# A change to a kernel

A Trainium2 kernel in raw Bass. Each change is traced through the code before it is run; then its result is given, and at the end why.

## The kernel

This version passes the check below. Parts that the changes do not touch are left out, as marked.

~~~python
from contextlib import ExitStack
import numpy as np
import concourse.bass as bass
from concourse import mybir
F32 = mybir.dt.float32
BF16 = mybir.dt.bfloat16
I32 = mybir.dt.int32
U32 = mybir.dt.uint32
ALU = mybir.AluOpType
ACT = mybir.ActivationFunctionType
AX_X = mybir.AxisListType.X
P = 128
HEADS = 16
HD = 8
CLAMP = 10000.0
DECAY_RATE = 0.01 * 0.01
EPS = 1e-5
SCORE_LIMIT = 40.0
SUM_LIMIT = 1e16
NPART = 3
TERMS = NPART * NPART * HD
def shape_constants(S, D):
    pos = np.arange(S, dtype=np.float64) - S // 2
    rows = np.stack([np.exp(-DECAY_RATE * pos), np.exp(DECAY_RATE * pos)]).astype(np.float32)
    j, i = np.arange(P)[:, None].astype(np.float64), np.arange(P)[None, :].astype(np.float64)
    diag = np.exp(-2 * DECAY_RATE * np.maximum(j - i, 0.0))
    head_sum = np.zeros((P, 32))
    head_sum[np.arange(D), 2 * (np.arange(D) // (2 * HD)) + np.arange(D) % 2] = 1.0
    lane = np.tile(np.arange(8, dtype=np.float64), (P, 4))
    pack = np.concatenate([np.eye(P), diag, head_sum, lane, np.ones((P, 1))], axis=1).astype(np.float32)
    c = np.arange(2 * S - P, dtype=np.float64)[None, :]
    band = np.exp(-DECAY_RATE * np.abs(c - j - (S - P))).astype(np.float32)
    return rows, pack, band
def block_kernel(nc, x, Wq, Wk, Wv, Wo, Wd, Wuk, Wuv, Wr, fc1, fc2, gate_w, up_w, down_w,
                 decay_rows, const_pack, decay_band, out):
    B, S, D = x.shape
    L = Wd.shape[1]
    E, _, F2 = fc1.shape
    F = F2 // 2
    NT = S // P
    HALF = S // 2
    CT = HALF // P
    PAIRS = B * HEADS // 2
    PPB = HEADS // 2
    NCH = B * 2
    NE = E + gate_w.shape[1] // F
    SCALE = float(np.float32(1.0) / (np.sqrt(np.float32(D)) + np.float32(1e-8)))
    NORM_LIMIT = (SCORE_LIMIT / SCALE) ** 2
# ... lines 49 to 52 left out
    parts_dram = nc.dram_tensor("parts_dram", (2, NPART, B * P, 2 * S), BF16, kind="Internal").ap()
    raw_dram = nc.dram_tensor("raw_dram", (2, B * P, S), F32, kind="Internal").ap()
    with ExitStack() as ctx:
        def sb(name, shape, dt=F32):
            return ctx.enter_context(nc.sbuf_tensor(name, shape, dt))
        def sem(name):
            return ctx.enter_context(nc.semaphore(name))
# ... lines 60 to 62 left out
        qT = sb("qT", [P, B * S])
        kT = sb("kT", [P, B * S])
        qkT = (qT, kT)
# ... lines 66 to 68 left out
        probs = sb("probs", [P, 6, S])
        stage = sb("stage", [P, 2, NPART, 2 * S], BF16)
        ptmp = sb("ptmp", [P, 2, S])
        rows_sb = sb("rows_sb", [P, 2, S])
# ... lines 73 to 91 left out
        Wr_sb = sb("Wr_sb", [P, E])
        late = stage[:, :, :, :].rearrange("p k a s -> p (k a s)").bitcast(F32)
        up_sb = late[:, 0:NE * 2 * F].rearrange("p (e n) -> p e n", e=NE)
        dn_sb = late[:, NE * 2 * F:NE * (2 * F + D)].rearrange("p (e n) -> p e n", e=NE)
# ... lines 96 to 100 left out
        ones = cpk[:, 2 * P + 64:2 * P + 65]
        x_tok = probs[:, 0:B, :]
        gflat = stacks[:, :].bitcast(F32)
        g_qk = gflat[0:HD, 0:4 * S].rearrange("d (k h s) -> d k h s", k=2, h=2)
        g_band = gflat[:, 4 * S:4 * S + 2 * S - P]
        g_q = gflat[0:HD, 6 * S:6 * S + P]
        g_scores, g_probs, g_pT = probs[:, 0, :], probs[:, 1, :], probs[:, 2, :]
        g_stat = test[:, 4:8]
        NB = HALF
        ev = [gflat[:, n * NB:(n + 1) * NB] for n in range(22)]
        x_res = [ptmp[:, 0, q * NB:(q + 1) * NB] for q in range(2)]
        a_chunk = [ptmp[:, 1, q * NB:(q + 1) * NB] for q in range(2)]
        y_pre, xn, xnT, aT = ((ev[16 + n], ev[n]) for n in range(4))
        outb, silu, part_e, acc = (ev[4 + 2 * n:6 + 2 * n] for n in range(4))
        hid = ev[12:15]
        ps = ctx.enter_context(nc.psum_tensor("ps", [P, 8, HALF], F32))
# ... lines 117 to 119 left out
        s_x = [sem(f"x_loaded{b}") for b in range(B)]
        wq_turned = sem("wq_turned")
        wkv_added, fold_done, fold_copied = sem("wkv_added"), sem("fold_done"), sem("fold_copied")
        xT_ready, xT_copied = sem("xT_ready"), sem("xT_copied")
        qk_ready, qk_kept = sem("qk_ready"), sem("qk_kept")
        v_ready, v_kept, v_squared = sem("v_ready"), sem("v_kept"), sem("v_squared")
        norm_ready, norm_maxed = sem("norm_ready"), sem("norm_maxed")
        prep_chain, stage_stored = sem("prep_chain"), sem("stage_stored")
        stage_ready = [sem("stage_ready_q"), sem("stage_ready_k")]
        test_ready, test_summed, flag_ready = sem("test_ready"), sem("test_summed"), sem("flag_ready")
        pad_zeroed, pads_zeroed = sem("pad_zeroed_by_dve"), sem("pads_zeroed_by_pool")
        pool_chain = sem("pool_chain")
        pool_stored = [sem("pool_stored_q"), sem("pool_stored_k")]
        pairs_stored = sem("pairs_stored")
        stack_loaded = [sem(f"stack_loaded{u}") for u in range(3)]
        scores_ready, diag_done = sem("scores_ready"), sem("diag_done")
        score_slots_free, prob_slots_free, exp_done = sem("score_slots_free"), sem("prob_slots_free"), sem("exp_done")
        v_copied, o_evacuated, o_turned, rec_done, o_kept = (sem(n) for n in ("v_copied", "o_evacuated", "o_turned", "rec_done", "o_kept"))
        g_raw, g_loaded, g_band_in, g_dve, g_pe, g_act = (sem(n) for n in ("g_raw", "g_loaded", "g_band_in", "g_dve", "g_pe", "g_act"))
# ... lines 139 to 143 left out
        c_var, c_rstd, c_xn, c_xnT, c_xnTk, c_lg = (sem(n) for n in ("var_done", "rstd_done", "xn_done", "xn_turned", "xn_kept", "logits_ready"))
        c_gap, c_exp, c_w = sem("gap_done"), sem("gap_exp"), sem("route_done")
        e_up, e_silu, e_hid, e_dn, e_part, e_acc = (sem(n) for n in ("up_ready", "silu_done", "hidden_done", "down_ready", "part_done", "acc_done"))
        c_shared, c_var2, c_rstd2, c_out = sem("shared_done"), sem("var2_done"), sem("rstd2_done"), sem("out_done")
        c_store = [sem("stored0"), sem("stored1")]
        block = ctx.enter_context(nc.Block())
        BODY_PAIRS = 3
        TPP = 2 * NT
        TPB = BODY_PAIRS * TPP
        ROUNDS = (PAIRS - 2) // BODY_PAIRS
        TAIL = ROUNDS * BODY_PAIRS
        FREE0 = 3
        LOADS = 2 * NPART * 16
        TILES = PAIRS * TPP
        G_LINKS = 9
        def apart(eng):
            eng.sem_inc(apart_ticks, 1)
        class Chain:
            def __init__(self, eng, s, per_call):
                self.eng, self.s, self.per_call = eng, s, per_call
            def start(self, call, offset=0):
                self.base, self.k = call * self.per_call + offset, 0
            def link(self, ins, wait=True):
                self.k += 1
                ins.then_inc(self.s, 1)
                if wait:
                    self.eng.wait_ge(self.s, self.base + self.k)
            def end(self):
                assert self.k == self.per_call, self.k
        at = [0]
        def small_tile(n, *dims):
            at[0] += n
            v = small[:, at[0] - n:at[0]]
            return v.rearrange("p (c k) -> p c k", c=CT) if dims else v
        stats = small_tile(CT * 6, 1)
        mv = small_tile(CT * 2, 1)
        stats2 = small_tile(CT * 6, 1)
        mv2 = small_tile(CT * 2, 1)
        var, rstd, var2, rstd2, gap, gexp, mhalf, ebase, w1, w2 = (small_tile(CT) for _ in range(10))
        logits, top8, idx_f, eq1, eq2 = (small_tile(CT * 8, 1) for _ in range(5))
        top_i = small_tile(CT * 8, 1).bitcast(U32)
        weights = [small_tile(CT * 8, 1) for _ in range(2)]
        @block.sync
        def _(sp):
# ... lines 188 to 193 left out
            sp.dma_start(Wq_sb[:, :], Wq).then_inc(s_wq, 16)
            for b in range(B):
                sp.dma_start(x_tok[:, b, :].rearrange("p (t d) -> p t d", t=NT), x_tiles[b]).then_inc(s_x[b], 16)
            for v in range(2):
                sp.dma_start(rows_sb[:, v, :], decay_rows[v:v + 1, :].to_broadcast([P, S])).then_inc(s_rows, 16)
            sp.dma_start(Wo_sb[:, :], Wo).then_inc(s_late_first, 16)
            sp.dma_start(Wr_sb[:, :], Wr).then_inc(s_late_first, 16)
            for v in range(2):
                for n in range(2):
                    sp.wait_ge(stage_ready[n], v + 1)
                    sp.dma_start(parts_dram[n, :, 0:P, v * S:(v + 1) * S].rearrange("a r s -> r a s"),
                                 stage[:, n, :, v * S:(v + 1) * S]).then_inc(stage_stored, 16)
            def load_pair(p, u):
                here = bass.ds(p * 2 * HD, 2 * HD)
                for a in range(NPART):
                    rows = slice(a * NPART * HD, (a + 1) * NPART * HD)
                    q_part = parts_dram[0, a:a + 1, here, :].rearrange("a (d h) s -> a d (h s)", h=2)
                    k_parts = parts_dram[1, :, here, :].rearrange("b (d h) s -> b d (h s)", h=2)
                    for n, src in ((0, q_part.to_broadcast([NPART, HD, 4 * S])), (1, k_parts)):
                        dst = sv[rows, u, n, :, :, :].rearrange("r h v s -> r (h v s)")
                        sp.dma_start(dst, src).then_inc(stack_loaded[u], 16)
            sp.wait_ge(stage_stored, 64)
            sp.wait_ge(pad_zeroed, 1)
# ... lines 217 to 233 left out
            with sp.Else():
# ... lines 235 to 238 left out
                for n in range(2):
                    sp.dma_start(raw_dram[n].rearrange("(b r) s -> r b s", b=B),
                                 qkT[n][:, :].rearrange("r (b s) -> r b s", b=B)).then_inc(g_raw, 16)
                sp.wait_ge(g_raw, 32)
                with sp.Fori(0, PAIRS) as p:
# ... lines 244 to 253 left out
            def chunk_io(c, q, first):
                if not first:
                    sp.wait_ge(c_y, c - 1)
                sp.dma_start(x_res[q].rearrange("p (t d) -> p t d", t=CT),
                             x_rows[bass.ds(c * HALF, HALF), :].rearrange("(t p) d -> p t d", p=P)).then_inc(c_x[q], 16)
            def chunk_store(c, q):
                sp.wait_ge(c_out, c + 1)
                sp.dma_start(out_rows[bass.ds(c * HALF, HALF), :].rearrange("(t p) d -> p t d", p=P),
                             outb[q].rearrange("p (t d) -> p t d", t=CT)).then_inc(c_store[q], 16)
            for q in range(2):
                sp.sem_inc(c_store[q], 16)
            chunk_io(0, 0, True)
            chunk_io(1, 1, True)
            with sp.Fori(0, NCH // 2 - 1) as i:
                for q in range(2):
                    chunk_io(i * 2 + (q + 2), q, False)
                    chunk_store(i * 2 + q, q)
            for q in range(2):
                chunk_store(NCH - 2 + q, q)
            for q in range(2):
                sp.wait_ge(c_store[q], 16 * NCH // 2 + 16)
        @block.gpsimd
        def _(pool):
            def split(src, n, v, k0):
                tab = rows_sb[:, v ^ n, :]
                hi, mid, lo = (stage[:, n, a, v * S:(v + 1) * S] for a in range(NPART))
                f, r = ptmp[:, 0, :], ptmp[:, 1, :]
                nc.gpsimd.tensor_tensor(f, src, tab, ALU.mult).then_inc(pool_chain, 1)
                nc.gpsimd.tensor_tensor(hi, src, tab, ALU.mult).then_inc(pool_chain, 1)
                pool.wait_ge(pool_chain, k0 + 2)
                nc.gpsimd.tensor_tensor(r, f, hi, ALU.subtract).then_inc(pool_chain, 1)
                nc.gpsimd.tensor_tensor(mid, f, hi, ALU.subtract).then_inc(pool_chain, 1)
                pool.wait_ge(pool_chain, k0 + 4)
                nc.gpsimd.tensor_tensor(lo, r, mid, ALU.subtract).then_inc(pool_chain, 1)
                pool.wait_ge(pool_chain, k0 + 5)
            for u in range(1, 3):
                nc.gpsimd.memset(sv[64:P, u].rearrange("r k h v s -> r (k h v s)").bitcast(F32), 0.0).then_inc(pads_zeroed, 1)
                pool.wait_ge(pads_zeroed, u)
            pool.wait_ge(s_wq, 16)
            for h in range(2):
                nc.gpsimd.tensor_copy(Wq_turned[:, :].rearrange("p (g d h) -> p h g d", g=PPB, h=2)[:, h],
                                      Wq_sb[:, :].rearrange("p (g h d) -> p h g d", g=PPB, h=2)[:, h]).then_inc(wq_turned, 1)
            pool.wait_ge(s_rows, 32)
            pool.wait_ge(qk_kept, 4)
            for v in range(2):
                split(kT[:, 0:S], 1, v, v * 5)
                pool.sem_inc(stage_ready[1], 1)
            pool.wait_ge(flag_ready, 1)
            fits = pool.value_load(flag[0:1, 0:1], min_val=0, max_val=P)
            with pool.If(fits >= P):
                pool.wait_ge(stage_stored, 64)
                pool.sem_inc(pairs_stored, PPB)
                with pool.Fori(1, B) as b:
                    for n in range(2):
                        for v in range(2):
                            split(qkT[n][:, bass.ds(b * S, S)], n, v, b * 20 + (n * 10 + v * 5 - 10))
                            apart(pool)
                        pool.dma_start(parts_dram[n, :, bass.ds(b * P, P), :].rearrange("a r s -> r a s"),
                                       stage[:, n, :, :]).then_inc(pool_stored[n], 16)
                    for n in range(2):
                        pool.wait_ge(pool_stored[n], b * 16)
                    pool.sem_inc(pairs_stored, PPB)
                pool.wait_ge(o_kept, PPB)
            with pool.Else():
                pool.wait_ge(attn_done, 1)
            nc.gpsimd.memset(mhalf, -0.5).then_inc(pool_const, 1)
            nc.gpsimd.memset(ebase, float(np.e)).then_inc(pool_const, 1)
            pool.wait_ge(pool_const, 2)
            def gather(c, b, q):
                if b is not None:
                    pool.wait_ge(c_xnTk, c)
                nc.gpsimd.tensor_copy(a_chunk[q].rearrange("t (o c h d) -> t o c h d", o=1, c=CT, h=HEADS),
                                      attn_chunk[:, bass.ds(0 if b is None else b, 1), q, :, :, :]).then_inc(c_a, 1)
            def ln_power(c):
                pool.wait_ge(c_var, c + 1)
                nc.gpsimd.tensor_tensor(rstd, var, mhalf, ALU.pow).then_inc(c_rstd, 1)
            def step(c, b, q, last, previous=True):
                if not last:
                    gather(c + 1, b + q, 1 - q)
                if previous:
                    finish(c - 1)
                pool.wait_ge(c_gap, c + 1)
                nc.gpsimd.tensor_tensor(gexp, ebase, gap, ALU.pow).then_inc(c_exp, 1)
                for e in range(E):
                    pool.wait_ge(e_part, c * E + (e + 1))
                    if e:
                        pool.wait_ge(e_acc, c * E + e)
                    nc.gpsimd.tensor_tensor(acc[q], xn[q] if e == 0 else acc[q], part_e[e % 2], ALU.add).then_inc(e_acc, 1)
                    if e == 3 and not last:
                        ln_power(c + 1)
            def finish(c):
                pool.wait_ge(c_var2, c + 1)
                nc.gpsimd.tensor_tensor(rstd2, var2, mhalf, ALU.pow).then_inc(c_rstd2, 1)
            gather(0, None, 0)
            ln_power(0)
            step(0, 0, 0, False, previous=False)
            with pool.Fori(0, NCH // 2 - 1) as i:
                step(i * 2 + 1, i, 1, False)
                step(i * 2 + 2, i + 1, 0, False)
            step(NCH - 1, NCH // 2 - 1, 1, True)
            finish(NCH - 1)
        @block.scalar
        def _(act):
            def turned(ap, order):
                return [ap.rearrange(f"p ({order}) -> p h g d", g=PPB, h=2)[:, h] for h in range(2)]
            k_weight = list(zip(turned(wfold[:, 2, :], "g d h"), turned(bank[4][:, 0:P], "g h d")))
            for done, copies in ((1, [(wfold[:, 0, :], bank[2][:, 0:P])]), (2, [(wfold[0:L, 1, :], bank[3][0:L, 0:P])]),
                                 (3, k_weight), (4, [(wfold[:, 3, :], bank[5][:, 0:P])])):
                act.wait_ge(fold_done, done)
                for dst, src in copies:
                    nc.scalar.activation(dst, src, ACT.Copy).then_inc(fold_copied, 1)
            for b in range(B):
                for h in range(2):
                    act.wait_ge(xT_ready, 2 * b + h + 1)
                    nc.scalar.activation(xT[:, b * S + h * HALF:b * S + (h + 1) * HALF], bank[h], ACT.Copy).then_inc(xT_copied, 1)
                for h in range(2):
                    if b:
                        act.wait_ge(norm_ready, 2 * b + h - 1)
                    for n in range(2):
                        act.wait_ge(qk_ready, 4 * b + 2 * h + n + 1)
                        src = bank[2 + 2 * h + n]
                        nc.scalar.activation(qkT[n][:, b * S + h * HALF:b * S + (h + 1) * HALF], src, ACT.Copy)
                        k = n * NCH + 2 * b + h
                        nc.scalar.activation(sq[:, h, n, :], src, ACT.Square, accum_out=sums[:, k:k + 1]).then_inc(qk_kept, 1)
                for h in range(2):
                    act.wait_ge(v_kept, 2 * b + h + 1)
                    if b or h:
                        act.wait_ge(v_squared, 2 * b + h)
                    k = 2 * NCH + 2 * b + h
                    nc.scalar.activation(sqv.rearrange("p (w t e) -> p w t e", w=PPB, t=CT),
                                         V_all[:, b * PPB:(b + 1) * PPB, CT * h:CT * (h + 1), :], ACT.Square,
                                         accum_out=sums[:, k:k + 1]).then_inc(v_squared, 1)
            def keep_a(c, q, src=bank[6]):
                act.wait_ge(c_aT, c + 1)
                nc.scalar.activation(aT[q], src, ACT.Copy).then_inc(c_aTk, 1)
            def keep_x(c, q, src=bank[6]):
                act.wait_ge(c_xnT, c + 1)
                nc.scalar.activation(xnT[q], src, ACT.Copy).then_inc(c_xnTk, 1)
            act.wait_ge(flag_ready, 1)
            fits = act.value_load(flag[0:1, 0:1], min_val=0, max_val=P)
            with act.If(fits >= P):
                with act.Fori(0, ROUNDS) as i:
                    for m in range(TPB):
                        if m % 2 == 0:
                            act.wait_ge(prob_slots_free, i * (TPB // 2) + (m // 2 + 1))
                        act.wait_ge(diag_done, i * TPB + (m + 1))
                        nc.scalar.activation(probs[:, m % 6, :], slot[m % 3], ACT.Exp, scale=SCALE).then_inc(score_slots_free, 1)
                for m in range(TAIL * TPP, TILES):
                    if m % 2 == 0:
                        act.wait_ge(prob_slots_free, m // 2 + 1)
                    act.wait_ge(diag_done, m + 1)
                    nc.scalar.activation(probs[:, m % 6, :], slot[m % 3], ACT.Exp, scale=SCALE).then_inc(score_slots_free, 1)
                    if m == TILES - TPP - 3:
                        keep_a(0, 0, bank[7])
                    if m == TILES - 3:
                        keep_x(0, 0, bank[7])
            with act.Else():
# ... lines 411 to 415 left out
                keep_x(0, 0, bank[7])
            def step(c, b, q, last):
                for e in range(NE):
                    act.wait_ge(e_up, c * NE + (e + 1))
                    nc.scalar.activation(silu[e % 2], bank[e % 2], ACT.Silu).then_inc(e_silu, 1)
                    if e == 2 and not last:
                        keep_a(c + 1, 1 - q)
                    if e == 8 and not last:
                        keep_x(c + 1, 1 - q)
            step(0, 0, 0, False)
            with act.Fori(0, NCH // 2 - 1) as i:
                step(i * 2 + 1, i, 1, False)
                step(i * 2 + 2, i + 1, 0, False)
            step(NCH - 1, NCH // 2 - 1, 1, True)
        @block.tensor
        def _(pe):
            mm = nc.tensor.matmul
            pe.wait_ge(s_pack, 16)
            pe.wait_ge(wkv_added, 1)
            nc.tensor.transpose(bank[2][:, 0:P], Wkv_sb[:, 2, :], ident).then_inc(fold_done, 1)
            pe.wait_ge(fold_copied, 1)
            mm(bank[3][0:L, 0:P], Wd_sb[:, :], wfold[:, 0, :], start=True, stop=True).then_inc(fold_done, 1)
            pe.wait_ge(fold_copied, 2)
            for n in range(2):
                mm(bank[4 + n][:, 0:P], wfold[0:L, 1, :], Wu_sb[:, n, :], start=True, stop=True).then_inc(fold_done, 1)
            pe.wait_ge(fold_copied, 5)
            pe.wait_ge(wq_turned, 2)
            for b in range(B):
                pe.wait_ge(s_x[b], 16)
                if b:
                    pe.wait_ge(xT_copied, 2 * b)
                for h in range(2):
                    for t in range(CT):
                        last = nc.tensor.transpose(bank[h][:, t * P:(t + 1) * P],
                                                   x_tok[:, b, (h * CT + t) * P:(h * CT + t + 1) * P], ident)
                    last.then_inc(xT_ready, 1)
                for h in range(2):
                    pe.wait_ge(xT_copied, 2 * b + h + 1)
                    if b:
                        pe.wait_ge(qk_kept, 4 * (b - 1) + 2 * h + 2)
                    rhs = xT[:, b * S + h * HALF:b * S + (h + 1) * HALF]
                    mm(bank[2 + 2 * h], Wq_turned[:, :], rhs, start=True, stop=True).then_inc(qk_ready, 1)
                    mm(bank[3 + 2 * h], wfold[:, 2, :], rhs, start=True, stop=True).then_inc(qk_ready, 1)
                for h in range(2):
                    if b or h:
                        pe.wait_ge(v_kept, 2 * b + h)
                    for t in range(CT):
                        k = b * S + (h * CT + t) * P
                        last = mm(bank[7][:, t * P:(t + 1) * P], xT[:, k:k + P], wfold[:, 3, :], start=True, stop=True)
                    last.then_inc(v_ready, 1)
                    pe.wait_ge(qk_kept, 4 * b + 2 * h + 2)
                    pe.wait_ge(norm_maxed, 2 * b + h + 1)
                    for n in range(2):
# ... lines 469 to 472 left out
            def turn_a(c, q, dst=bank[6]):
                pe.wait_ge(c_a, c + 1)
                for t in range(CT):
                    last = nc.tensor.transpose(dst[:, t * P:(t + 1) * P], a_chunk[q][:, t * P:(t + 1) * P], ident)
                last.then_inc(c_aT, 1)
            def project(c, q):
                pe.wait_ge(c_aTk, c + 1)
                for t in range(CT):
                    last = mm(bank[7][:, t * P:(t + 1) * P], aT[q][:, t * P:(t + 1) * P], Wo_sb[:, :], start=True, stop=True)
                last.then_inc(c_wo, 1)
            def turn_x(c, q, dst=bank[6]):
                pe.wait_ge(c_xn, c + 1)
                for t in range(CT):
                    last = nc.tensor.transpose(dst[:, t * P:(t + 1) * P], xn[q][:, t * P:(t + 1) * P], ident)
                last.then_inc(c_xnT, 1)
            pe.wait_ge(flag_ready, 1)
            fits = pe.value_load(flag[0:1, 0:1], min_val=0, max_val=P)
            with pe.If(fits >= P):
                def score_tile(i, m):
                    u, kt, h = (m // TPP) % BODY_PAIRS, (m % TPP) // 2, m % 2
                    if m % TPP == 0:
                        pe.wait_ge(stack_loaded[u], (i + m // TPB) * LOADS + LOADS)
                    pe.wait_ge(score_slots_free, i * TPB + (m + 1))
                    cuts = sorted({0, kt * P, HALF, S})
                    for lo, hi in zip(cuts, cuts[1:]):
                        v = 0 if lo >= kt * P else 1
                        last = mm(slot[m % 3][:, lo:hi], sv[:, u, 1, h, v, kt * P:(kt + 1) * P], sv[:, u, 0, h, v, lo:hi],
                                  start=True, stop=True)
                    last.then_inc(scores_ready, 1)
# ... lines 502 to 514 left out
                def turn_output(i, p):
                    pe.wait_ge(o_evacuated, i * BODY_PAIRS + (p + 1))
                    for c in range(CT):
                        last = nc.tensor.transpose(bank[7][:, c * P:(c + 1) * P], osb[:, c * P:(c + 1) * P], ident)
                    last.then_inc(o_turned, 1)
                LAST = (PAIRS - 1) * NT
                def chunk_0(g):
                    if g == LAST - 3:
                        pe.wait_ge(s_late_first, 2 * 16)
                        pe.wait_ge(o_kept, PAIRS - 2)
                        turn_a(0, 0, bank[7])
                    if g == LAST - 1:
                        project(0, 0)
                    if g == LAST:
                        pe.wait_ge(c_y, 1)
                    if g == LAST + 5:
                        pe.wait_ge(o_kept, PAIRS - 1)
                        turn_x(0, 0, bank[7])
                def group_step(i, g, tiles_left=True):
                    if tiles_left or 2 * g + 4 < TILES:
                        score_tile(i, 2 * g + 4)
                    if not tiles_left:
                        chunk_0(g)
                    if g % NT == 0 and g:
                        turn_output(i, g // NT - 1)
                    output_group(i, g)
                    if tiles_left or 2 * g + 5 < TILES:
                        score_tile(i, 2 * g + 5)
# ... lines 543 to 575 left out
            pe.wait_ge(s_late, 5 * 16)
            def route(c, q):
                pe.wait_ge(c_xnTk, c + 1)
                pe.wait_ge(c_y, c + 1)
                for t in range(CT):
                    last = mm(bank[7][:, t * E:(t + 1) * E], xnT[q][:, t * P:(t + 1) * P], Wr_sb[:, :], start=True, stop=True)
                last.then_inc(c_lg, 1)
            def up(c, q, e):
                pe.wait_ge(e_hid, c * NE + (e + 1))
                if e == 0:
                    pe.wait_ge(c_xnTk, c + 1)
                mm(bank[e % 2], up_sb[:, e, 0:F], xnT[q], start=True, stop=True)
                mm(bank[2 + e % 2], up_sb[:, e, F:2 * F], xnT[q], start=True, stop=True).then_inc(e_up, 1)
            def down(c, e):
                pe.wait_ge(e_hid, c * NE + (e + 3))
                if e == 0:
                    pe.wait_ge(c_shared, c + 1)
                elif e >= 2:
                    pe.wait_ge(e_part, c * E + (e - 1))
                for t in range(CT):
                    last = mm(bank[4 + e % 2][:, t * P:(t + 1) * P], hid[e % 3][:, t * P:(t + 1) * P], dn_sb[:, e, :], start=True, stop=True)
                last.then_inc(e_dn, 1)
            def down_shared(c):
                pe.wait_ge(e_hid, c * NE + (NE + 2))
                pe.wait_ge(e_part, c * E + (E - 1))
                for t in range(CT):
                    mm(bank[4][:, t * P:(t + 1) * P], hid[E % 3][:, t * P:(t + 1) * P], dn_sb[:, E, :], start=True, stop=False)
                    last = mm(bank[4][:, t * P:(t + 1) * P], hid[(E + 1) % 3][:, t * P:(t + 1) * P], dn_sb[:, E + 1, :], start=False, stop=True)
                last.then_inc(e_dn, 1)
            def step(c, b, q, last):
                up(c, q, 0)
                for e in range(1, NE):
                    up(c, q, e)
                    if not last and e == 3:
                        pe.wait_ge(c_lgk, c + 1)
                        project(c + 1, 1 - q)
                    if e < E:
                        down(c, e - 1)
                    if e == NE - 1:
                        down(c, E - 1)
                        if not last:
                            route(c + 1, 1 - q)
                    if not last:
                        if e == 1:
                            pe.wait_ge(c_xnTk, c + 1)
                            turn_a(c + 1, 1 - q)
                        if e == 7:
                            turn_x(c + 1, 1 - q)
                down_shared(c)
            pe.wait_ge(attn_done, 1)
            route(0, 0)
            step(0, 0, 0, False)
            with pe.Fori(0, NCH // 2 - 1) as i:
                step(i * 2 + 1, i, 1, False)
                step(i * 2 + 2, i + 1, 0, False)
            step(NCH - 1, NCH // 2 - 1, 1, True)
        @block.vector
        def _(dve):
            tt, ts = nc.vector.tensor_tensor, nc.vector.tensor_scalar
            dve.wait_ge(s_wkv, 80)
            tt(Wkv_sb[:, 2, :], Wkv_sb[:, 0, :], Wkv_sb[:, 1, :], ALU.add).then_inc(wkv_added, 1)
            for u in range(1):
                nc.vector.memzero(sv[64:P, u].rearrange("r k h v s -> r (k h v s)").bitcast(F32)).then_inc(pad_zeroed, 1)
# ... lines 639 to 645 left out
            def link(ins):
                links[0] += 1
                ins.then_inc(prep_chain, 1)
                dve.wait_ge(prep_chain, links[0])
            for b in range(B):
                for h in range(2):
                    dve.wait_ge(v_ready, 2 * b + h + 1)
                    nc.vector.tensor_copy(V_all[:, b * PPB:(b + 1) * PPB, CT * h:CT * (h + 1), :].rearrange("p w t e -> p t w e"),
                                          bank[7].rearrange("p (t w e) -> p t w e", t=CT, w=PPB)).then_inc(v_kept, 1)
                    dve.wait_ge(norm_ready, 2 * b + h + 1)
                    nc.vector.reduce_max(nmax[:, 2 * b + h:2 * b + h + 1], bank[6][0:64, :], AX_X).then_inc(norm_maxed, 1)
                if b < 2:
                    v = b
                    dve.wait_ge(qk_kept, 4)
                    dve.wait_ge(s_rows, 32)
                    hi, mid, lo = (stage[:, 0, a, v * S:(v + 1) * S] for a in range(NPART))
                    f, r = probs[:, 4, :], probs[:, 5, :]
                    link(tt(f, qT[:, 0:S], rows_sb[:, v, :], ALU.mult))
                    link(nc.vector.tensor_copy(hi, f))
                    link(tt(r, f, hi, ALU.subtract))
                    link(nc.vector.tensor_copy(mid, r))
                    link(tt(lo, r, mid, ALU.subtract))
                    dve.sem_inc(stage_ready[0], 1)
            dve.wait_ge(norm_maxed, 2 * B + 1)
            link(nc.vector.reduce_max(testv[0:64, 0:1], nmax[:, :], AX_X))
            link(nc.vector.tensor_copy(testv[0:32, 1:2], testv[32:64, 0:1]))
            link(tt(testv[0:32, 2:3], testv[0:32, 0:1], testv[0:32, 1:2], ALU.mult))
            link(ts(test[0:32, 0:1], testv[0:32, 2:3], NORM_LIMIT, None, ALU.is_le))
            dve.wait_ge(v_squared, 2 * B)
            dve.wait_ge(qk_kept, 4 * B)
            link(ts(testv[:, :], sums[:, :], SUM_LIMIT, None, ALU.is_le))
            link(nc.vector.tensor_reduce(test[:, 1:2], testv[:, :], AX_X, ALU.min))
            tt(test[:, 2:3], test[:, 0:1], test[:, 1:2], ALU.mult).then_inc(test_ready, 1)
            dve.wait_ge(test_summed, 1)
            nc.vector.tensor_copy(flag[0:1, 0:1], bank[0][0:1, 0:1]).then_inc(flag_ready, 1)
# ... lines 681 to 684 left out
            rt = Chain(dve, route_chain, 8)
            def statistics(chain, src, st, m, v, s):
                for t in range(CT):
                    last = nc.vector.bn_stats(st[:, t, :], src[:, t * P:(t + 1) * P])
                chain.link(last)
                apart(dve)
                for t in range(CT):
                    last = nc.vector.bn_aggr(m[:, t, :], st[:, t, :])
                chain.link(last)
                ts(v, m[:, :, 1], EPS, None, ALU.add).then_inc(s, 1)
            def normal_rows(dst, src, m, r):
                for t in range(CT):
                    last = ts(dst[:, t * P:(t + 1) * P], src[:, t * P:(t + 1) * P], m[:, t, 0:1], r[:, t:t + 1], ALU.subtract, ALU.mult)
                return last
            def ln1_statistics(c, i, q):
                ln.start(c)
                dve.wait_ge(c_x[q], i * 16 + 16)
                dve.wait_ge(c_wo, c + 1)
                tt(y_pre[q], bank[7], x_res[q], ALU.add).then_inc(c_y, 1)
                dve.wait_ge(c_y, c + 1)
                statistics(ln, y_pre[q], stats, mv, var, c_var)
            def ln1_rows(c, q):
                dve.wait_ge(c_rstd, c + 1)
                normal_rows(xn[q], y_pre[q], mv, rstd).then_inc(c_xn, 1)
            with dve.If(fits >= P):
                def copy_v(i, p):
                    nc.vector.tensor_copy(Vring[:, p % 3, :, :, 0:HD],
                                          V_all[:, bass.ds(i * BODY_PAIRS + p, 1), :, :].rearrange("r o t (h d) -> r (o t) h d", h=2)).then_inc(v_copied, 1)
                def fix_diagonal(i, m):
                    kt = (m % TPP) // 2
                    dve.wait_ge(scores_ready, i * TPB + (m + 1))
                    d = slot[m % 3][:, kt * P:(kt + 1) * P]
                    tt(d, d, diag_fix, ALU.mult).then_inc(diag_done, 1)
                def evacuate(i, p):
                    dve.wait_ge(prob_slots_free, (i * BODY_PAIRS + (p + 1)) * NT + FREE0)
                    nc.vector.tensor_copy(osb[:, :], bank[6]).then_inc(o_evacuated, 1)
                def normalise(i, p):
                    dve.wait_ge(o_turned, i * BODY_PAIRS + (p + 1))
                    o = bank[7].rearrange("t (c g r) -> t g c r", c=CT, g=4)
                    rv = rec[:, :].rearrange("t (g c) -> t g c", g=4)
                    nc.vector.reciprocal(rv, o[:, :, :, HD]).then_inc(rec_done, 1)
                    dve.wait_ge(rec_done, i * BODY_PAIRS + (p + 1))
                    tt(attn_pair[:, bass.ds(i * BODY_PAIRS + p, 1), :, :, :].rearrange("t o g c d -> t (o g c) d"),
                       o[:, :, :, 0:HD].rearrange("t g c d -> t g c d"),
                       rv.unsqueeze(3).to_broadcast([P, 4, CT, HD]), ALU.mult).then_inc(o_kept, 1)
                def tile_step(i, m, final=False):
                    r, p = m % TPP, m // TPP
                    if r == 3:
                        evacuate(i, p - 1)
                    fix_diagonal(i, m)
                    if r == 6:
                        normalise(i, p - 1)
                    if r == 10 and not (final and p == PAIRS - 1):
                        copy_v(i, p + 1)
# ... lines 739 to 756 left out
            with dve.Else():
# ... lines 758 to 760 left out
                with dve.Fori(0, PAIRS) as p:
                    dve.wait_ge(g_loaded, p * 32 + 32)
                    apart(dve)
                    for h in range(2):
                        with dve.Fori(0, NT) as t:
# ... lines 766 to 780 left out
                            chain.end()
                dve.sem_inc(attn_done, 1)
                ln1_statistics(0, 0, 0)
                ln1_rows(0, 0)
            def route(c, q):
                rt.start(c)
                dve.wait_ge(c_lg, c + 1)
                nc.vector.tensor_copy(logits, bank[7][:, 0:CT * E].rearrange("t (c e) -> t c e", c=CT)).then_inc(c_lgk, 1)
                dve.wait_ge(c_lgk, c + 1)
                apart(dve)
                for t in range(CT):
                    last = nc.vector.max(top8[:, t, :], logits[:, t, :])
                rt.link(last)
                tt(gap, top8[:, :, 1], top8[:, :, 0], ALU.subtract).then_inc(c_gap, 1)
                for t in range(CT):
                    last = nc.vector.max_index(top_i[:, t, :], top8[:, t, :], logits[:, t, :])
                rt.link(last)
                rt.link(nc.vector.tensor_copy(idx_f, top_i))
                lanes = lane8.rearrange("t (c e) -> t c e", c=CT)
                tt(eq1, lanes, idx_f[:, :, 0:1].to_broadcast([P, CT, E]), ALU.is_equal)
                tt(eq2, lanes, idx_f[:, :, 1:2].to_broadcast([P, CT, E]), ALU.is_equal)
                dve.wait_ge(c_exp, c + 1)
                rt.link(ts(w2, gexp, 1.0, None, ALU.add))
                rt.link(nc.vector.reciprocal(w1, w2))
                rt.link(tt(w2, gexp, w1, ALU.mult))
                tt(eq1, eq1, w1.unsqueeze(2).to_broadcast([P, CT, E]), ALU.mult)
                rt.link(tt(eq2, eq2, w2.unsqueeze(2).to_broadcast([P, CT, E]), ALU.mult))
                rt.link(tt(weights[q], eq1, eq2, ALU.add))
                rt.end()
            def hidden(c, e):
                dve.wait_ge(e_silu, c * NE + (e + 1))
                tt(hid[e % 3], silu[e % 2], bank[2 + e % 2], ALU.mult).then_inc(e_hid, 1)
            def weigh(c, q, e):
                dve.wait_ge(e_dn, c * (E + 1) + (e + 1))
                if e >= 2:
                    dve.wait_ge(e_acc, c * E + (e - 1))
                tt(part_e[e % 2].rearrange("t (c d) -> t c d", c=CT), bank[4 + e % 2].rearrange("t (c d) -> t c d", c=CT),
                   weights[q][:, :, e:e + 1].to_broadcast([P, CT, P]), ALU.mult).then_inc(e_part, 1)
            def step(c, i, q, last, previous=True):
                for e in range(NE):
                    hidden(c, e)
                    if e == 1 and previous:
                        ln2_statistics(c - 1, 1 - q)
                    if e == 2:
                        route(c, q)
                        weigh(c, q, 0)
                    if 2 <= e <= E - 1:
                        weigh(c, q, e - 1)
                    if e == 3 and previous:
                        ln2_rows(c - 1, 1 - q)
                    if e == 4 and not last:
                        ln1_statistics(c + 1, i + q, 1 - q)
                    if e == 5 and not last:
                        ln1_rows(c + 1, 1 - q)
                weigh(c, q, E - 1)
                dve.wait_ge(e_dn, c * (E + 1) + (E + 1))
                dve.wait_ge(e_acc, c * E + E)
                dve.wait_ge(c_store[q], i * 16 + 16)
                tt(outb[q], bank[4], acc[q], ALU.add).then_inc(c_shared, 1)
            def ln2_statistics(c, q):
                ln2.start(c)
                dve.wait_ge(c_shared, c + 2)
                statistics(ln2, outb[q], stats2, mv2, var2, c_var2)
            def ln2_rows(c, q):
                dve.wait_ge(c_rstd2, c + 1)
                normal_rows(outb[q], outb[q], mv2, rstd2).then_inc(c_out, 1)
            dve.sem_inc(c_shared, 1)
            dve.sem_inc(e_hid, 2)
            step(0, 0, 0, False, previous=False)
            with dve.Fori(0, NCH // 2 - 1) as i:
                step(i * 2 + 1, i, 1, False)
                step(i * 2 + 2, i + 1, 0, False)
            step(NCH - 1, NCH // 2 - 1, 1, True)
            ln2_statistics(NCH - 1, 1)
            ln2_rows(NCH - 1, 1)
_INS = ["L0_attn_x", "L0_attn_Wq", "L0_attn_Wk", "L0_attn_Wv", "L0_attn_Wo", "L0_attn_W_down_kv", "L0_attn_W_up_k",
        "L0_attn_W_up_v", "L0_ffn_w_router", "L0_ffn_fc1_w", "L0_ffn_fc2_w", "L0_ffn_gate_w", "L0_ffn_up_w", "L0_ffn_down_w"]
def kernel(**inputs):
    import concourse.bacc as _bacc
    from concourse.bass_utils import run_bass_kernel_spmd as _run
    nc = _bacc.Bacc("TRN2", target_bir_lowering=False, num_devices=1)
    shape = inputs["L0_attn_x"].shape
    consts = dict(zip(("decay_rows", "const_pack", "decay_band"), shape_constants(shape[1], shape[2])))
    arrays, args = {}, []
    for name, a in [(n, inputs[n]) for n in _INS] + list(consts.items()):
        a = np.ascontiguousarray(a)
        arrays[f"in_{name}"] = a
        args.append(nc.dram_tensor(f"in_{name}", a.shape, mybir.dt.from_np(a.dtype), kind="ExternalInput").ap())
    out = nc.dram_tensor("out_0", shape, F32, kind="ExternalOutput").ap()
# ... lines 870 to 873 left out
~~~

## The check

Each version is built for the chip and then run in the instruction-level simulator with its race detector on. The run must end, and the outputs must be finite and agree with the reference within bounds. A version can fail by a data race, a semaphore race, a deadlock, NaN or inf, wrong values, a read of memory that it has not written, or a refusal by the build. The simulator fills memory that was never written with NaN and refuses most reads of bytes that still belong to an earlier tile.

## Change 1, to the kernel above

~~~diff
--- before.py
+++ after.py
@@ -200,7 +200,7 @@
             sp.dma_start(Wr_sb[:, :], Wr).then_inc(s_late_first, 16)
             for v in range(2):
                 for n in range(2):
-                    sp.wait_ge(stage_ready[n], v + 1)
+                    sp.wait_ge(stage_ready[n], v + 1 + (n * v))
                     sp.dma_start(parts_dram[n, :, 0:P, v * S:(v + 1) * S].rearrange("a r s -> r a s"),
                                  stage[:, n, :, v * S:(v + 1) * S]).then_inc(stage_stored, 16)
             def load_pair(p, u):
@@ -274,10 +274,10 @@
                 sp.wait_ge(c_store[q], 16 * NCH // 2 + 16)
         @block.gpsimd
         def _(pool):
-            def split(src, n, v, k0):
-                tab = rows_sb[:, v ^ n, :]
-                hi, mid, lo = (stage[:, n, a, v * S:(v + 1) * S] for a in range(NPART))
-                f, r = ptmp[:, 0, :], ptmp[:, 1, :]
+            def split(src, n, v, k0, tokens=S):
+                tab = rows_sb[:, v ^ n, 0:tokens]
+                hi, mid, lo = (stage[:, n, a, v * S:v * S + tokens] for a in range(NPART))
+                f, r = ptmp[:, 0, 0:tokens], ptmp[:, 1, 0:tokens]
                 nc.gpsimd.tensor_tensor(f, src, tab, ALU.mult).then_inc(pool_chain, 1)
                 nc.gpsimd.tensor_tensor(hi, src, tab, ALU.mult).then_inc(pool_chain, 1)
                 pool.wait_ge(pool_chain, k0 + 2)
@@ -295,8 +295,8 @@
                                       Wq_sb[:, :].rearrange("p (g h d) -> p h g d", g=PPB, h=2)[:, h]).then_inc(wq_turned, 1)
             pool.wait_ge(s_rows, 32)
             pool.wait_ge(qk_kept, 4)
-            for v in range(2):
-                split(kT[:, 0:S], 1, v, v * 5)
+            for v, tokens in ((0, S), (1, HALF)):
+                split(kT[:, 0:tokens], 1, v, v * 5, tokens)
                 pool.sem_inc(stage_ready[1], 1)
             pool.wait_ge(flag_ready, 1)
             fits = pool.value_load(flag[0:1, 0:1], min_val=0, max_val=P)
@@ -327,14 +327,17 @@
             def ln_power(c):
                 pool.wait_ge(c_var, c + 1)
                 nc.gpsimd.tensor_tensor(rstd, var, mhalf, ALU.pow).then_inc(c_rstd, 1)
+            def gap_power(c):
+                pool.wait_ge(c_gap, c + 1)
+                nc.gpsimd.tensor_tensor(gexp, ebase, gap, ALU.pow).then_inc(c_exp, 1)
             def step(c, b, q, last, previous=True):
                 if not last:
                     gather(c + 1, b + q, 1 - q)
                 if previous:
                     finish(c - 1)
-                pool.wait_ge(c_gap, c + 1)
-                nc.gpsimd.tensor_tensor(gexp, ebase, gap, ALU.pow).then_inc(c_exp, 1)
                 for e in range(E):
+                    if e == E - 1 and not last:
+                        gap_power(c + 1)
                     pool.wait_ge(e_part, c * E + (e + 1))
                     if e:
                         pool.wait_ge(e_acc, c * E + e)
@@ -346,6 +349,7 @@
                 nc.gpsimd.tensor_tensor(rstd2, var2, mhalf, ALU.pow).then_inc(c_rstd2, 1)
             gather(0, None, 0)
             ln_power(0)
+            gap_power(0)
             step(0, 0, 0, False, previous=False)
             with pool.Fori(0, NCH // 2 - 1) as i:
                 step(i * 2 + 1, i, 1, False)
@@ -362,10 +366,12 @@
                 act.wait_ge(fold_done, done)
                 for dst, src in copies:
                     nc.scalar.activation(dst, src, ACT.Copy).then_inc(fold_copied, 1)
-            for b in range(B):
+            def keep_xT(b):
                 for h in range(2):
                     act.wait_ge(xT_ready, 2 * b + h + 1)
                     nc.scalar.activation(xT[:, b * S + h * HALF:b * S + (h + 1) * HALF], bank[h], ACT.Copy).then_inc(xT_copied, 1)
+            keep_xT(0)
+            for b in range(B):
                 for h in range(2):
                     if b:
                         act.wait_ge(norm_ready, 2 * b + h - 1)
@@ -375,6 +381,8 @@
                         nc.scalar.activation(qkT[n][:, b * S + h * HALF:b * S + (h + 1) * HALF], src, ACT.Copy)
                         k = n * NCH + 2 * b + h
                         nc.scalar.activation(sq[:, h, n, :], src, ACT.Square, accum_out=sums[:, k:k + 1]).then_inc(qk_kept, 1)
+                if b < B - 1:
+                    keep_xT(b + 1)
                 for h in range(2):
                     act.wait_ge(v_kept, 2 * b + h + 1)
                     if b or h:
@@ -440,15 +448,15 @@
                 mm(bank[4 + n][:, 0:P], wfold[0:L, 1, :], Wu_sb[:, n, :], start=True, stop=True).then_inc(fold_done, 1)
             pe.wait_ge(fold_copied, 5)
             pe.wait_ge(wq_turned, 2)
-            for b in range(B):
+            def turn_batch(b):
                 pe.wait_ge(s_x[b], 16)
-                if b:
-                    pe.wait_ge(xT_copied, 2 * b)
                 for h in range(2):
                     for t in range(CT):
                         last = nc.tensor.transpose(bank[h][:, t * P:(t + 1) * P],
                                                    x_tok[:, b, (h * CT + t) * P:(h * CT + t + 1) * P], ident)
                     last.then_inc(xT_ready, 1)
+            turn_batch(0)
+            for b in range(B):
                 for h in range(2):
                     pe.wait_ge(xT_copied, 2 * b + h + 1)
                     if b:
@@ -456,6 +464,8 @@
                     rhs = xT[:, b * S + h * HALF:b * S + (h + 1) * HALF]
                     mm(bank[2 + 2 * h], Wq_turned[:, :], rhs, start=True, stop=True).then_inc(qk_ready, 1)
                     mm(bank[3 + 2 * h], wfold[:, 2, :], rhs, start=True, stop=True).then_inc(qk_ready, 1)
+                if b < B - 1:
+                    turn_batch(b + 1)
                 for h in range(2):
                     if b or h:
                         pe.wait_ge(v_kept, 2 * b + h)
@@ -602,10 +612,12 @@
                     mm(bank[4][:, t * P:(t + 1) * P], hid[E % 3][:, t * P:(t + 1) * P], dn_sb[:, E, :], start=True, stop=False)
                     last = mm(bank[4][:, t * P:(t + 1) * P], hid[(E + 1) % 3][:, t * P:(t + 1) * P], dn_sb[:, E + 1, :], start=False, stop=True)
                 last.then_inc(e_dn, 1)
-            def step(c, b, q, last):
-                up(c, q, 0)
+            def step(c, b, q, last, started=0):
+                if not started:
+                    up(c, q, 0)
                 for e in range(1, NE):
-                    up(c, q, e)
+                    if e >= started:
+                        up(c, q, e)
                     if not last and e == 3:
                         pe.wait_ge(c_lgk, c + 1)
                         project(c + 1, 1 - q)
@@ -622,9 +634,11 @@
                         if e == 7:
                             turn_x(c + 1, 1 - q)
                 down_shared(c)
+            up(0, 0, 0)
+            up(0, 0, 1)
             pe.wait_ge(attn_done, 1)
             route(0, 0)
-            step(0, 0, 0, False)
+            step(0, 0, 0, False, started=2)
             with pe.Fori(0, NCH // 2 - 1) as i:
                 step(i * 2 + 1, i, 1, False)
                 step(i * 2 + 2, i + 1, 0, False)
@@ -654,18 +668,18 @@
                                           bank[7].rearrange("p (t w e) -> p t w e", t=CT, w=PPB)).then_inc(v_kept, 1)
                     dve.wait_ge(norm_ready, 2 * b + h + 1)
                     nc.vector.reduce_max(nmax[:, 2 * b + h:2 * b + h + 1], bank[6][0:64, :], AX_X).then_inc(norm_maxed, 1)
-                if b < 2:
-                    v = b
+                if b < 3:
+                    n, v, t0 = ((0, 0, 0), (0, 1, 0), (1, 1, HALF))[b]
                     dve.wait_ge(qk_kept, 4)
                     dve.wait_ge(s_rows, 32)
-                    hi, mid, lo = (stage[:, 0, a, v * S:(v + 1) * S] for a in range(NPART))
-                    f, r = probs[:, 4, :], probs[:, 5, :]
-                    link(tt(f, qT[:, 0:S], rows_sb[:, v, :], ALU.mult))
+                    hi, mid, lo = (stage[:, n, a, v * S + t0:(v + 1) * S] for a in range(NPART))
+                    f, r = probs[:, 4, t0:S], probs[:, 5, t0:S]
+                    link(tt(f, qkT[n][:, t0:S], rows_sb[:, v ^ n, t0:S], ALU.mult))
                     link(nc.vector.tensor_copy(hi, f))
                     link(tt(r, f, hi, ALU.subtract))
                     link(nc.vector.tensor_copy(mid, r))
                     link(tt(lo, r, mid, ALU.subtract))
-                    dve.sem_inc(stage_ready[0], 1)
+                    dve.sem_inc(stage_ready[n], 1)
             dve.wait_ge(norm_maxed, 2 * B + 1)
             link(nc.vector.reduce_max(testv[0:64, 0:1], nmax[:, :], AX_X))
             link(nc.vector.tensor_copy(testv[0:32, 1:2], testv[32:64, 0:1]))
@@ -821,10 +835,7 @@
                     hidden(c, e)
                     if e == 1 and previous:
                         ln2_statistics(c - 1, 1 - q)
-                    if e == 2:
-                        route(c, q)
-                        weigh(c, q, 0)
-                    if 2 <= e <= E - 1:
+                    if 1 <= e <= E - 1:
                         weigh(c, q, e - 1)
                     if e == 3 and previous:
                         ln2_rows(c - 1, 1 - q)
@@ -833,6 +844,8 @@
                     if e == 5 and not last:
                         ln1_rows(c + 1, 1 - q)
                 weigh(c, q, E - 1)
+                if not last:
+                    route(c + 1, 1 - q)
                 dve.wait_ge(e_dn, c * (E + 1) + (E + 1))
                 dve.wait_ge(e_acc, c * E + E)
                 dve.wait_ge(c_store[q], i * 16 + 16)
@@ -846,6 +859,7 @@
                 normal_rows(outb[q], outb[q], mv2, rstd2).then_inc(c_out, 1)
             dve.sem_inc(c_shared, 1)
             dve.sem_inc(e_hid, 2)
+            route(0, 0)
             step(0, 0, 0, False, previous=False)
             with dve.Fori(0, NCH // 2 - 1) as i:
                 step(i * 2 + 1, i, 1, False)
~~~

### Trace

1. The hunks in the diff's order.
 - sync: the wait on `stage_ready[n]` becomes `v + 1 + (n * v)`.
 - gpsimd: `split` gains `tokens`; batch 0 of k uses S tokens for v=0 and HALF for v=1.
 - gpsimd: `gap_power` leaves the head of `step`; it is called for c+1 at e == E-1 and once before the steps.
 - scalar: `keep_xT(b+1)` runs after the q/k copies of batch b.
 - tensor: `turn_batch(b+1)` (banks 0 and 1) moves the same way, and its `xT_copied` wait goes.
 - tensor: `up(0,0,0)` and `up(0,0,1)` precede the `attn_done` wait; `step` gains `started`.
 - vector: the prep block has a third trip, for `stage[:, 1]` v=1, tokens HALF to S, and it increments `stage_ready[1]`.
 - vector: `route(c+1)` moves to the tail of `step`, `weigh(c,q,0)` goes to e=1, and `route(0,0)` runs before the steps.

2. Batch size. `(PAIRS - 2) // BODY_PAIRS` with PAIRS = 8B should leave no remainder, or a fixed tail; B=4 gives 30/3 = 10 rounds, TAIL = 30. `x_tok = probs[:, 0:B]` beside DVE scratch in probs 4 and 5 fits B=4. The third prep trip therefore exists at b=2.

3. Do the stage writes overlap? Pool v=0 writes columns 0:S of `stage[:, 1]`, and pool v=1 writes S:S+HALF. DVE writes S+HALF:2S. They are disjoint. The table is `rows_sb[:, v ^ n, t0:S]`, row 0 for n=1, v=1, which matches the pool's. Source `kT[:, HALF:S]` is covered by `qk_kept >= 4`. The DVE scratch is reused only behind `prep_chain` waits. The bytes come out right.

4. The counts of `stage_ready[1]`. The incrementers are now:
 - pool after split v=0: `pool.sem_inc(stage_ready[1], 1)`;
 - pool after split v=1: the same;
 - DVE at b=2: `dve.sem_inc(stage_ready[n], 1)` with n=1.
 The total is 3. The sync waits are n=1, v=0: 1 + 0 = 1; and n=1, v=1: 2 + 1 = 3. For n=0 they are 1 and 2, with DVE alone supplying two. The wait for 3 needs every increment, so it is sound.

5. Can the wait for 1 be met by the wrong increment? It guards the DMA of `stage[:, 1, :, 0:S]`, which pool's v=0 split writes. The DVE increment at b=2 also takes the semaphore from 0 to 1 if it comes first. What would order it after pool's first one? DVE's waits up to there are `s_wkv`, `v_ready`, `norm_ready`, `qk_kept >= 4`, `s_rows`, `prep_chain`, apart from the left-out lines before the loop. `v_ready` and `norm_ready` come from PE. PE waits on `wq_turned`, which pool raises before its splits, then on `s_x`, `xT_copied`, `qk_kept`, `v_kept`, `norm_maxed`. ACT waits on PE and DVE. None waits for `pool_chain` or `stage_ready[1]`. Pool itself starts its splits on `s_rows` and `qk_kept >= 4`, the same events DVE uses. Engines are unsynchronised except through semaphores, as the Trainium skill's architecture overview says.

6. Is sync's own position a help? Before the n=1, v=0 wait it holds only `stage_ready[0] >= 1`, which is DVE's b=0 part. It does not tie pool and DVE. So on a legal schedule DVE's b=2 increment satisfies the wait while pool is still writing `stage[:, 1, :, 0:S]`. In likely timing pool comes first: its two multiplies, two subtracts and one more precede, while DVE must pass two more batches. The numbers would then be right, but two unordered engines can meet one wait. A detector that works on ordering reports this at the semaphore. The unordered store of stage bytes is its consequence.

7. The xT move. `turn_batch(b+1)` overwrites banks 0 and 1; PE has already waited for `xT_copied` 2b+1 and 2b+2 in the q/k loop, the value the deleted wait asked for. For b=0 that is 2. ACT `keep_xT(b+1)` comes after q/k copies that PE fed before `turn_batch(b+1)`. No cycle.

8. The early `up` calls. They write banks 0, 2, then 1, 3. `e_hid` reaches 2 only from `dve.sem_inc(e_hid, 2)`, behind DVE's attention program; `s_late` 80 covers the weights and `c_xnTk >= 1` covers `xnT`. ACT's `keep_x(0,0,bank[7])` follows its exps up to m = TILES-3; the last exps are followed by PE's output groups, whose waits are left out. DVE's sem_inc precedes `route(0,0)`, and `attn_done` does not depend on these `up` calls in the printed Else branch; the If branch's increment is left out. No fault shows in the printed lines.

9. The route move. c=0: PE `route(0,0)` raises `c_lg`, DVE raises `c_gap`, pool's `gap_power(0)` raises `c_exp`; DVE proceeds to `hidden`. ACT can run silu 0 and 1 meanwhile. Middle chunk c: DVE `weigh(7)` needs `e_dn` 9c+8, from `down(c,7)` at e=9, and `e_acc` 8c+6, which pool's e=5 gives. Pool at e=7 waits for `c_gap` c+2, which DVE gives after `weigh(7)` once PE's route of c+1 at e=9 has run; then pool adds e=7, and DVE's `e_acc` 8c+8 is met. Last chunk: neither side routes. Bank 7 is guarded by `c_y` and, before the next `project`, by `c_lgk`.

10. `weigh(c,q,0)` at e=1 waits for `down(c,0)`, issued by PE at e=1 after `up(c,q,1)`, needing `e_hid` 10c+3, that is hidden 0, and `c_shared` c+1. Both are already given. `weights[1-q]` is written while `weights[q]` was last read by an earlier `weigh`; the other buffer's readers finished a chunk ago, shown by `e_part` and `e_acc`. This closes.

11. Weighing. Routing, transposes and the split bytes hold. The one fault is the shared `stage_ready[1]`: the sync wait for 1 can be met by pool's or DVE's increment, unordered with each other. It stands on any schedule as an ordering fault and is met early, before attention. The forecast is a semaphore race, with a data race on `stage` as the less likely name for it.

Verdict before the run: it fails with a semaphore race (chance of passing: 5 in 100).

### Result

The version failed with a semaphore race.

~~~text
SemaphoreRace: DVE (I-2962) increments semaphore 126:stage_ready_k from 2 to 3 and is not ordered after SP (I-70)'s wait for it >= 1, which can be met by Pool (I-351) (incremented it to 1) and also by this update: on hardware the wait may pass after either.
~~~

## Trying a fix

Step 5 found it: on semaphore 126, `stage_ready_k`, SP's wait for 1 (I-70) can be met by Pool's I-351 or by DVE's I-2962, here the update from 2 to 3. The repair can count DVE's part where only DVE increments, which `stage_ready[0]` offers.

~~~diff
--- before.py
+++ after.py
@@ -201,5 +201,7 @@
             for v in range(2):
                 for n in range(2):
-                    sp.wait_ge(stage_ready[n], v + 1 + (n * v))
+                    sp.wait_ge(stage_ready[n], v + 1)
+                    if n * v:
+                        sp.wait_ge(stage_ready[0], 3)
                     sp.dma_start(parts_dram[n, :, 0:P, v * S:(v + 1) * S].rearrange("a r s -> r a s"),
                                  stage[:, n, :, v * S:(v + 1) * S]).then_inc(stage_stored, 16)
@@ -680,5 +682,5 @@
                     link(nc.vector.tensor_copy(mid, r))
                     link(tt(lo, r, mid, ALU.subtract))
-                    dve.sem_inc(stage_ready[n], 1)
+                    dve.sem_inc(stage_ready[0], 1)
             dve.wait_ge(norm_maxed, 2 * B + 1)
             link(nc.vector.reduce_max(testv[0:64, 0:1], nmax[:, :], AX_X))
~~~

`stage_ready[1]` then has Pool's two increments only, and `stage_ready[0]` has DVE's three, each count in one engine's order. The fourth store still waits for both halves: Pool's 2 and DVE's 3. DVE's third increment needs nothing from SP's stores in printed code, so no cycle appears. No semaphore or memory is added. The main risk is a fault in the moved route or early `up` calls that the first message hid. Chance of passing: 87 in 100.

The patched version passed the check.

The run confirms that the patched version passes the whole check; it was not run on a chip. The patch cures the fault and gives up no part of the change. It adds no order beyond what the change asked for, since `stage_ready[0]` at 3 means DVE's three parts and SP had already waited for the first two.

## Why change 1 failed

A wait for at least a count is safe from an increment that it did not count if that increment is ordered after the wait or after the increments that the wait counted. Before the change each of the two semaphores had one producer: DVE for `stage_ready[0]`, Pool for `stage_ready[1]`. Each count therefore named one finished part, in its producer's own order.

On a chip, engines synchronise only through semaphores, as the Trainium skill's architecture overview says. If DVE came first, SP could store `stage[:, 1, :, 0:S]` before Pool had filled it. Such an order is legal but looks unlikely in time (not run).

The trace in hindsight. Steps 4 to 6 decided it: three increments, waits for 1 and 3, and no printed wait tying Pool to DVE. Step 6 also expected "pool comes first", which the message bears out. Step 2 took B=4 from the shape of the code, since B is not printed. Steps 5 and 8 leaned partly on left-out lines and said so. The patched version keeps the moved `xT` transposes, the early `up` calls and the moved `route`, so what steps 7 to 10 argue is borne out in the simulator only.

To carry over. When a second engine starts to increment a semaphore that already has a producer, check every wait on it: with equal increments, as here, a wait for less than the full total may be met by either producer unless each increment that it does not count is ordered after the wait or after the increments that it counts. That holds even if the final wait counts them all.
